# A change to a kernel

A Trainium2 kernel in raw Bass. Each change is traced through the code before it is run; then its result is given, and at the end why.

## The inputs

The reference program's inputs, by name, type and shape:

~~~text
x: float32 [4, 256, 128]
ctx_1024: float32 [4, 1601, 128]
mask_Bx1xSxS2_ff0: float32 [4, 1, 256, 1601]
L0_xattn_Wq: float32 [128, 128]
L0_xattn_bq: float32 [128]
L0_xattn_Wk: float32 [128, 128]
L0_xattn_bk: float32 [128]
L0_xattn_Wv: float32 [128, 128]
L0_xattn_bv: float32 [128]
L0_xattn_Wo: float32 [128, 128]
L0_xattn_bo: float32 [128]
L0_ffn_Wp: float32 [128, 128]
L0_ffn_sim_matrix: float32 [8, 128]
L0_ffn_temperature: float32 []
L0_ffn_W1: float32 [8, 128, 512]
L0_ffn_b1: float32 [8, 512]
L0_ffn_W2: float32 [8, 512, 128]
L0_ffn_b2: float32 [8, 128]
~~~

## The kernel

This version passes the check below. Parts that the changes do not touch are left out, as marked.

~~~python
from contextlib import ExitStack
import concourse.bass as bass
from concourse import mybir
ALU = mybir.AluOpType
ACT = mybir.ActivationFunctionType
AX_X = mybir.AxisListType.X
F32 = mybir.dt.float32
BF16 = mybir.dt.bfloat16
U32 = mybir.dt.uint32
P = 128
LN_EPS = 1e-5
L2_EPS = 1e-12
MASK_SCALE = -1e9
SUM_FLOOR = 1e-36
# ... lines 15 to 20 stand in the diff
    KV = ctx_kv.shape[1]
    E, _, F = W1.shape
    H = 16
    HD = D // H
    HG = 4
# ... lines 26 to 29 left out
    NCH = -(-KV // P)
    KEYS = [min(P, KV - c * P) for c in range(NCH)]
    SLOTS = HG * NCH
    TT = S // P
    NT = B * TT
    FC = F // P
    EF = E * FC
    GW = D + E
    INV_SQRT_D = float(D) ** -0.5
    BANK = 512
    NK4 = -(-NCH // 4)
    NM2 = -(-NCH // 2)
    MB = 3
    before = [("bias", 0, 0)] + [("ctxT", 0, i) for i in range(NK4)] + [("kT", 0, i) for i in range(NK4)] + \
        [("xnT0", 0, i) for i in range(NT // 4)] + [("q", 0, i) for i in range(B * S // BANK)] + \
        [("shift", 0, 0)] + [("v", 0, i) for i in range(NK4)] + [("maskT", 0, i) for i in range(MB)]
# ... lines 46 to 64 stand in the diff
        def psum(name, shape):
            return ctx.enter_context(nc.psum_tensor(name, shape, F32))
        xs = sb("xs", [P, NT, D])
        ctx_nat = sb("ctx_nat", [P, NCH, D])
        mask_nat = sb("mask_nat", [P, MB, TT, 2 * P])
        maskT = sb("maskT", [P, NCH, S])
        ctxT = sb("ctxT", [P, KV])
        kT = sb("kT", [P, KV])
# ... lines 73 to 75 left out
        qstack = sb("qstack", [KROWS, B, PAIRS, 2, S], BF16)
        vals = sb("vals", [P, NCH, H, HD + 1])
        masked = sb("masked", [P, 2, 4 * S])
        probs = sb("probs", [P, 2, 4 * S])
        w1 = sb("w1", [P, E, F])
        w2 = sb("w2", [P, EF, D])
        wq, wk, wv, wp = (sb(n, [P, D]) for n in ("wq", "wk", "wv", "wp"))
        wo = sb("wo", [P, D])
        bv_all, bo_all = sb("bv_all", [P, D]), sb("bo_all", [P, D])
        bias_rows = sb("bias_rows", [EF + 2, D])
        bias_cols = sb("bias_cols", [P, EF + 2])
        b2_rows = sb("b2_rows", [E, D])
        sim_rows = sb("sim_rows", [E, D])
        simT = sb("simT", [P, E])
        tiny = sb("tiny", [P, 16])
# ... lines 91 to 96 left out
        iota8 = sb("iota8", [P, E])
# ... lines 98 to 101 left out
        qs = sb("qs", [P, B * S])
        kmax = sb("kmax", [P, 1])
        ub = sb("ub", [P, S])
        shift = sb("shift", [H, S])
        shift_part = [sb(f"shift_part{i}", [H, S], BF16) for i in range(PARTS)]
        osum = sb("osum", [P, S])
        onat = sb("onat", [P, TT, H, HD])
        onT = sb("onT", [P, S])
        xn2 = sb("xn2", [P, TT, D])
        xn2T = sb("xn2T", [P, S])
        graw = sb("graw", [P, TT, E])
        gsc = sb("gsc", [P, TT, E])
        sumsq = sb("sumsq", [P, TT])
        rnorm = sb("rnorm", [P, TT])
        junk = sb("junk", [P, D])
        top = sb("top", [P, TT, 8])
        topi = sb("topi", [P, TT, 8], U32)
        topf = sb("topf", [P, TT, 8])
        diff = sb("diff", [P, TT])
# ... lines 121 to 123 left out
        comb = sb("comb", [P, TT, E])
        hot = sb("hot", [P, E])
        combT = sb("combT", [E, S])
# ... lines 127 to 131 left out
        hid = sb("hid", [P, HALF * FC, S])
# ... lines 133 to 144 left out
        ffn = [psum(f"ffn{i}", [P, BANK]) for i in range(2)]
# ... lines 146 to 152 left out
        def attempt(ctx, exact):
            steps = list(before)
            at_slot = {(b, slot): [] for b in range(B) for slot in range(SLOTS)}
            for b in range(B):
                own = {(kind, b + rel, part) for _, kind, rel, part in first_batch} if b == 0 else set()
                planned = (first_batch if b == 0 else []) + [s for s in during if (s[1], b + s[2], s[3]) not in own]
                if exact:
                    planned = [(0 if s[1] == "maskT" and s[2] == 0 else s[0],) + s[1:] for s in planned]
                for slot, kind, rel, part in sorted(planned):
                    if 0 <= b + rel < B and (kind, b + rel, part) not in before:
                        at_slot[b, slot].append((len(steps), kind, b + rel, part))
                        steps.append((kind, b + rel, part))
            first_after = len(steps)
            steps += after
            number = {s: n for n, s in enumerate(steps)}
            by_scalar = [sum(k in BY_SCALAR for k, _, _ in steps[:n + 1]) for n in range(len(steps))]
            by_vector = [n + 1 - by_scalar[n] for n in range(len(steps))]
            def sem(name):
                return ctx.enter_context(nc.semaphore(name + ("_exact" if exact else "")))
            x_in, w_in, ctx_in, w1_in, w2_in = (sem(n) for n in ("x_in", "w_in", "ctx_in", "w1_in", "w2_in"))
# ... lines 173 to 199 left out
            xn2_ready = sem("xn2_ready")
            sq_done = sem("sq_done")
            sq_pool = sem("sq_pool")
            rnorm_ready = sem("rnorm_ready")
            diff_ready = sem("diff_ready")
# ... lines 205 to 212 stand in the diff
            fine_ready = sem("fine_ready")
            top_scored, top_masked = sem("top_scored"), sem("top_masked")
# ... lines 215 to 220 stand in the diff
            def _(sp):
                def load_ctx(b):
                    full = (NCH - 1) * P
                    if b > 0:
                        sp.wait_ge(misc_full, number["ctxT", b - 1, NK4 - 1] + 1)
# ... lines 226 to 236 left out
                def stack_keys(b, hg):
                    sp.wait_ge(ksplit_done, b + 1)
                    if b > 0:
                        sp.wait_ge(scored, (b - 1) * SLOTS + (hg + 1) * NCH)
                    for pair in (2 * hg, 2 * hg + 1):
                        for t, (kp, _) in enumerate(TERMS):
# ... lines 243 to 262 left out
                for b in range(B):
                    if b == 0:
                        sp.dma_start(w1[:, :, :], W1.rearrange("e d f -> d e f")).then_inc(w1_in, 16)
                        for hg in range(HG):
                            sp.wait_ge(qs_in[hg], 16 * 2 * len(TERMS))
                        sp.dma_start(w2[:, :, :], W2.rearrange("e (c p) d -> p (e c) d", p=P)).then_inc(w2_in, 16)
# ... lines 269 to 277 left out
                    if b > 0:
                        sp.wait_ge(result_ready, b)
                        sp.dma_start(out[b - 1].rearrange("(t p) d -> p t d", p=P),
                                     xs[:, (b - 1) * TT:b * TT, :]).then_inc(out_done, 16)
                sp.wait_ge(result_ready, B)
                sp.dma_start(out[B - 1].rearrange("(t p) d -> p t d", p=P), xs[:, (B - 1) * TT:, :]).then_inc(out_done, 16)
                sp.wait_ge(out_done, 16 * B)
            @block.gpsimd
            def _(pool):
                chain = [0]
                def link(ins):
                    chain[0] += 1
                    ins.then_inc(pool_step, 1)
                    pool.wait_ge(pool_step, chain[0])
# ... lines 292 to 303 left out
                nc.gpsimd.iota(iota8[:, :], pattern=[[1, E]], base=0, channel_multiplier=0,
# ... lines 305 to 307 left out
                def split_keys(b):
                    pool.wait_ge(act_took, by_scalar[number["kT", b, NK4 - 1]])
                    if b > 0:
                        pool.wait_ge(ks_in[HG - 1], 16 * 2 * len(TERMS) * b)
                    link(nc.gpsimd.tensor_copy(kpart[0][:, :], kT[:, :]))
                    pool.wait_ge(kstat_done, b + 1)
                    link(nc.gpsimd.tensor_tensor(kT[:, :], kT[:, :], kpart[0][:, :], ALU.subtract))
                    link(nc.gpsimd.tensor_copy(kpart[1][:, :], kT[:, :]))
                    nc.gpsimd.tensor_tensor(kpart[2][:, :], kT[:, :], kpart[1][:, :],
                                            ALU.subtract).then_inc(ksplit_done, 1)
                pool.wait_ge(qhalf_ready, 2 * PARTS)
                for hg in range(HG):
                    for pair in (2 * hg, 2 * hg + 1):
                        for t, (_, qp) in enumerate(TERMS):
# ... lines 322 to 324 left out
                nc.gpsimd.tensor_tensor(tiny[0:E, 3:4], tiny[0:E, 2:3], minus_half[0:E, 0:1],
                                        ALU.pow).then_inc(rsim_ready, 1)
                for b in range(B + 1):
# ... lines 328 to 331 left out
                    if b > 0:
                        pool.wait_ge(sq_pool, b + 1)
                        nc.gpsimd.tensor_tensor(rnorm[:, :], sumsq[:, :], minus_half[:, 0:TT],
                                                ALU.pow).then_inc(rnorm_ready, 1)
                    if b + 1 < B:
# ... lines 337 to 351 stand in the diff
                        if steps[m][0] in BY_SCALAR:
                            pe.wait_ge(act_took, by_scalar[m])
                        else:
                            pe.wait_ge(dve_took, by_vector[m])
                    misc = bank_of(n)
                    last = None
                    if kind == "bias":
# ... lines 359 to 361 left out
                    elif kind == "xnT0":
                        pe.wait_ge(xn1_ready, 4 * (i + 1))
                        for j in range(4):
                            c = 4 * i + j
                            last = nc.tensor.transpose(misc[:, j * P:(j + 1) * P], xn1[:, c * D:(c + 1) * D], ident[:, :])
                    elif kind == "q":
# ... lines 368 to 371 left out
                    elif kind == "ctxT":
                        pe.wait_ge(ctx_in, 32 * (b + 1))
                        for j, c in enumerate(range(4 * i, min(4 * i + 4, NCH))):
                            k = KEYS[c]
                            last = nc.tensor.transpose(misc[:, j * P:j * P + k], ctx_nat[0:k, c, :], ident[0:k, 0:k])
                    elif kind == "kT":
                        pe.wait_ge(act_took, by_scalar[number["ctxT", b, NK4 - 1]])
                        k0, k1 = i * BANK, min((i + 1) * BANK, KV)
                        last = nc.tensor.matmul(misc[:, 0:k1 - k0], wk[:, :], ctxT[:, k0:k1], start=True, stop=True)
                    elif kind == "v":
                        if b == 0:
                            pe.wait_ge(w_in, 16 * 8)
                        pe.wait_ge(act_took, by_scalar[number["ctxT", b, NK4 - 1]])
                        for j, c in enumerate(range(4 * i, min(4 * i + 4, NCH))):
                            k = KEYS[c]
                            last = nc.tensor.matmul(misc[0:k, j * P:(j + 1) * P], ctxT[:, c * P:c * P + k], wv[:, :],
                                                    start=True, stop=True)
                    elif kind == "maskT":
                        n4 = b * NM2 + i
                        pe.wait_ge(mask_in[n4 % MB], 16 * (n4 // MB + 1))
                        for j, c in enumerate(range(2 * i, min(2 * i + 2, NCH))):
                            k = KEYS[c]
                            for t in range(TT):
                                at = j * S + t * P
                                last = nc.tensor.transpose(misc[0:k, at:at + P], mask_nat[:, n4 % MB, t, j * P:j * P + k],
                                                           ident[:, :])
                    elif kind == "shift":
                        pe.wait_ge(ub_ready, b + 1)
                        last = nc.tensor.matmul(misc[0:H, 0:S], negblk[:, :], ub[:, :], start=True, stop=True)
                    elif kind == "simT":
                        pe.wait_ge(sn_ready, 1)
                        last = nc.tensor.transpose(misc[:, 0:E], sim_rows[:, :], ident[0:E, 0:E])
                    elif kind == "WpT":
                        last = nc.tensor.transpose(misc[:, 0:D], wp[:, :], ident[:, :])
                    elif kind == "WpSim":
# ... lines 407 to 415 left out
                    elif kind == "onT":
                        pe.wait_ge(dve_took, by_vector[number["oT", b, HG - 1]])
# ... lines 418 to 429 left out
                    elif kind == "gate":
                        pe.wait_ge(dve_took, by_vector[number["xnT", b, 0]])
# ... lines 432 to 438 left out
                    elif kind == "b2":
                        pe.wait_ge(dve_took, by_vector[number["combT", b, 0]])
                        for t in range(TT):
                            last = nc.tensor.matmul(misc[:, t * D:(t + 1) * D], combT[:, t * P:(t + 1) * P],
# ... lines 443 to 459 left out
                def scores(b, hg, ch):
                    g = b * SLOTS + hg * NCH + ch
# ... lines 462 to 488 left out
                def values(g):
                    b, hg, ch = g // SLOTS, g % SLOTS // NCH, g % NCH
                    if ch == 0 and g > 0:
                        pe.wait_ge(pv_taken, g // NCH)
                    pe.wait_ge(exp_done, g + 1)
                    k = KEYS[ch]
                    for j in range(4):
                        last = nc.tensor.matmul(pv[32 * j:32 * j + HD + 1, 0:S], vals[0:k, ch, 4 * hg + j, :],
# ... lines 497 to 525 stand in the diff
                pe.wait_ge(act_took, by_scalar[len(before) - 1])
                pe.wait_ge(dve_took, by_vector[len(before) - 1])
                for b in range(B):
                    for slot in range(SLOTS):
                        g = b * SLOTS + slot
                        for step in at_slot[b, slot]:
                            misc_step(*step)
                        if exact and slot % NCH == 0:
                            largest(b, slot // NCH)
# ... lines 535 to 556 stand in the diff
                    misc = bank_of(n)
                    if kind in BY_SCALAR:
                        act.wait_ge(misc_full, n + 1)
                    if kind == "ctxT":
                        if b > 0 and i == 0:
                            act.wait_ge(misc_full, number["v", b - 1, NK4 - 1] + 1)
                        k0, k1 = i * BANK, min((i + 1) * BANK, KV)
                        nc.scalar.activation(ctxT[:, k0:k1], misc[:, 0:k1 - k0], ACT.Copy).then_inc(act_took, 1)
                    elif kind == "kT":
                        if b > 0 and i == 0:
                            act.wait_ge(ksplit_done, b)
                        elif b == 0 and i == 0:
                            act.wait_ge(dve_took, 1)
                        k0, k1 = i * BANK, min((i + 1) * BANK, KV)
                        nc.scalar.activation(kT[:, k0:k1], misc[:, 0:k1 - k0], ACT.Identity,
                                             bias=bias_cols[:, EF + 1:EF + 2]).then_inc(act_took, 1)
                    elif kind == "maskT":
                        c0, c1 = 2 * i, min(2 * i + 2, NCH)
                        if b > 0:
                            act.wait_ge(masked_done, b * SLOTS - NCH + c1)
                        k = KEYS[c1 - 1]
                        nc.scalar.activation(maskT[0:k, c0:c1, :].rearrange("p c s -> p (c s)"),
                                             misc[0:k, 0:(c1 - c0) * S], ACT.Copy, scale=MASK_SCALE).then_inc(act_took, 1)
                    elif kind == "onT":
                        nc.scalar.activation(onT[:, :], misc[:, 0:S], ACT.Copy).then_inc(act_took, 1)
                    elif kind == "gate":
                        act.wait_ge(misc_full, n + 1)
                        for t in range(TT):
                            nc.scalar.activation(junk[:, :], misc[:, t * GW:t * GW + D], ACT.Square,
                                                 accum_out=sumsq[:, t:t + 1]).then_inc(sq_done, 1)
                            act.wait_ge(sq_done, b * TT + t + 1)
                def weigh(b):
                    act.wait_ge(diff_ready, b + 1)
                    nc.scalar.activation(ediff[:, :], diff[:, :], ACT.Exp).then_inc(ediff_ready, 1)
                def exps(g):
                    k = KEYS[g % NCH]
                    act.wait_ge(masked_done, g + 1)
# ... lines 594 to 611 stand in the diff
                                 (b2_rows[:, :], b2), (sim_rows[:, :], sim), (wp[:, :], Wp), (wo[:, :], Wo),
                                 (tiny[:, 0:1], bass.AP(temp.tensor, temp.offset, [[0, P], [1, 1]]))):
                    act.dma_start(dst, src).then_inc(w_in, 16)
                for n, (kind, b, i) in enumerate(before):
                    misc_step(n, kind, b, i)
                    if kind == "kT" and i == NK4 - 1:
                        act.wait_ge(act_took, by_scalar[n])
                        nc.scalar.activation(kpart[0][:, :], kT[:, :], ACT.Copy).then_inc(kcopy_done, 1)
                    if kind == "q" and i == B * S // BANK - 1:
                        act.wait_ge(qsplit_done, 1)
                        for part in range(PARTS):
                            for a in range(2):
                                nc.scalar.activation(qhalf[part][:, :, a, :],
                                                     qpart[part].rearrange("p (b s) -> p b s", b=B), ACT.Copy,
                                                     scale=half[:, a:a + 1]).then_inc(qhalf_ready, 1)
                    if kind == "shift":
                        act.wait_ge(krest_done, 1)
                        nc.scalar.activation(kpart[1][:, :], kT[:, :], ACT.Copy).then_inc(kcopy_done, 1)
                for b in range(B):
                    for slot in range(SLOTS):
                        for step in at_slot[b, slot]:
# ... lines 633 to 648 stand in the diff
                def link(ins):
                    chain[0] += 1
                    ins.then_inc(dve_step, 1)
                    dve.wait_ge(dve_step, chain[0])
                def moments_of(tile, n):
                    link(nc.vector.bn_stats(stats[:, n, :], tile))
                    link(nc.vector.bn_aggr(moments[:, n, :], stats[:, n, :]))
                def split_keys_first():
                    dve.wait_ge(kcopy_done, 1)
                    dve.wait_ge(kstat_done, 1)
                    nc.vector.tensor_tensor(kT[:, :], kT[:, :], kpart[0][:, :], ALU.subtract).then_inc(krest_done, 1)
                    bound(0)
                    dve.wait_ge(kcopy_done, 2)
                    nc.vector.tensor_tensor(kpart[2][:, :], kT[:, :], kpart[1][:, :],
                                            ALU.subtract).then_inc(ksplit_done, 1)
                def key_extremes(b):
                    dve.wait_ge(act_took, by_scalar[number["kT", b, NK4 - 1]])
                    nc.vector.tensor_reduce(kmax[:, :], kT[:, :], AX_X, ALU.max,
                                            apply_absolute_value=True).then_inc(kstat_done, 1)
                def bound(b):
                    dve.wait_ge(kstat_done, b + 1)
                    link(nc.vector.tensor_scalar(ub[:, :], qs[:, b * S:(b + 1) * S], kmax[:, :], None, ALU.mult))
                    nc.vector.scalar_tensor_tensor(out=ub[:, :], in0=ub[:, :], scalar=-1.0, in1=ub[:, :],
                                                   op0=ALU.mult, op1=ALU.max).then_inc(ub_ready, 1)
                def misc_step(n, kind, b, i):
# ... lines 674 to 681 left out
                    elif kind == "bias":
                        nc.vector.tensor_copy(bias_cols[:, :], misc[:, 0:EF + 2]).then_inc(dve_took, 1)
                    elif kind == "xnT0":
                        nc.vector.tensor_copy(xn1T[:, i * BANK:(i + 1) * BANK], misc[:, :]).then_inc(dve_took, 1)
                    elif kind == "q":
# ... lines 687 to 689 left out
                        nc.vector.tensor_scalar(qs[:, sl], misc[:, :], bias_cols[:, EF:EF + 1], INV_SQRT_D, ALU.add,
                                                ALU.mult).then_inc(dve_took, 1)
                        if i == B * S // BANK - 1:
                            dve.wait_ge(dve_took, by_vector[n])
                            link(nc.vector.tensor_copy(qpart[0], qs[:, :]))
                            link(nc.vector.tensor_tensor(qrest, qs[:, :], qpart[0], ALU.subtract))
                            link(nc.vector.tensor_copy(qpart[1], qrest))
                            nc.vector.tensor_tensor(qpart[2], qrest, qpart[1], ALU.subtract).then_inc(qsplit_done, 1)
                    elif kind == "v":
# ... lines 699 to 702 left out
                        bvv = bass.AP(bvv.tensor, bvv.offset, [list(bvv.ap[0]), [0, w]] + [list(d) for d in bvv.ap[1:]])
                        nc.vector.tensor_tensor(vals[0:k, c0:c1, :, 0:HD],
                                                misc[0:k, 0:w * D].rearrange("p (c h d) -> p c h d", c=w, d=HD),
                                                bvv, ALU.add).then_inc(dve_took, 1)
                    elif kind == "shift":
                        if b > 0:
                            dve.wait_ge(shift_in, 16 * PARTS * b)
                        if exact:
                            nc.vector.memset(shift[:, :], 0.0).then_inc(dve_took, 1)
                        else:
                            nc.vector.tensor_copy(shift[:, :], misc[0:H, 0:S]).then_inc(dve_took, 1)
                        dve.wait_ge(dve_took, by_vector[n])
                        link(nc.vector.tensor_copy(shift_part[0][:, :], shift[:, :]))
                        link(nc.vector.tensor_tensor(shift[:, :], shift[:, :], shift_part[0][:, :], ALU.subtract))
                        link(nc.vector.tensor_copy(shift_part[1][:, :], shift[:, :]))
                        nc.vector.tensor_tensor(shift_part[2][:, :], shift[:, :], shift_part[1][:, :],
                                                ALU.subtract).then_inc(shift_ready, 1)
                    elif kind == "simT":
                        nc.vector.tensor_copy(simT[:, :], misc[:, 0:E]).then_inc(dve_took, 1)
                    elif kind == "WpT":
                        nc.vector.tensor_copy(wg[:, 0:D], misc[:, 0:D]).then_inc(dve_took, 1)
                    elif kind == "WpSim":
                        nc.vector.tensor_copy(wg[:, D:GW], misc[:, 0:E]).then_inc(dve_took, 1)
                    elif kind == "oT":
                        o = misc[:, 0:S].rearrange("p (t r) -> p t r", r=32)
# ... lines 728 to 733 left out
                        r = bass.AP(inv.tensor, inv.offset, [list(d) for d in inv.ap] + [[0, HD]])
                        nc.vector.tensor_tensor(onat[:, :, 4 * i:4 * i + 4, :],
                                                misc[:, 0:S].rearrange("p (t j r) -> p t j r", t=TT, r=32)[:, :, :, 0:HD],
                                                r, ALU.mult).then_inc(dve_took, 1)
                    elif kind == "wo":
                        at = slice(b * TT, (b + 1) * TT)
                        nc.vector.tensor_tensor(xs[:, at, :], xs[:, at, :],
                                                misc[:, 0:TT * D].rearrange("p (t d) -> p t d", t=TT),
                                                ALU.add).then_inc(dve_took, 1)
                        dve.wait_ge(dve_took, by_vector[n])
                        for t in range(TT):
                            moments_of(xs[:, b * TT + t, :], t)
                        nc.vector.tensor_scalar(var_eps[:, 0:TT], moments[:, 0:TT, 1], LN_EPS, None,
                                                ALU.add).then_inc(ve_ready, 1)
                    elif kind == "xnT":
                        nc.vector.tensor_copy(xn2T[:, :], misc[:, 0:S]).then_inc(dve_took, 1)
                    elif kind == "gate":
                        dve.wait_ge(sq_done, TT * (b + 1))
                        nc.vector.tensor_copy(graw[:, :, :], misc[:, 0:TT * GW].rearrange(
                            "p (t g) -> p t g", t=TT)[:, :, D:GW]).then_inc(dve_took, 1)
                        nc.vector.tensor_scalar(sumsq[:, :], sumsq[:, :], L2_EPS ** 2, None, ALU.max).then_inc(sq_pool, 1)
                    elif kind == "combT":
# ... lines 756 to 761 stand in the diff
                def normalise(b):
                    dve.wait_ge(rstd_ready, b + 2)
                    for t in range(TT):
                        last = nc.vector.tensor_scalar(xn2[:, t, :], xs[:, b * TT + t, :], moments[:, t, 0:1],
                                                       rstd[:, t:t + 1], ALU.subtract, ALU.mult)
# ... lines 767 to 781 stand in the diff
                    link(nc.vector.reciprocal(p1[:, :], den[:, :]))
                    link(nc.vector.tensor_tensor(p2[:, :], ediff[:, :], p1[:, :], ALU.mult))
                    for t in range(TT):
                        link(nc.vector.tensor_scalar(hot[:, :], iota8[:, :], topf[:, t, 0:1], p1[:, t:t + 1],
                                                     ALU.is_equal, ALU.mult))
                        link(nc.vector.tensor_scalar(comb[:, t, :], iota8[:, :], topf[:, t, 1:2], p2[:, t:t + 1],
                                                     ALU.is_equal, ALU.mult))
                        link(nc.vector.tensor_tensor(comb[:, t, :], comb[:, t, :], hot[:, :], ALU.add))
                    dve.sem_inc(comb_ready, 1)
                def norm_sim():
                    link(nc.vector.reciprocal(tiny[:, 1:2], tiny[:, 0:1]))
                    link(nc.vector.tensor_tensor(junk[0:E, :], sim_rows[:, :], sim_rows[:, :], ALU.mult))
                    link(nc.vector.tensor_reduce(tiny[0:E, 4:5], junk[0:E, :], AX_X, ALU.add))
                    nc.vector.tensor_scalar(tiny[0:E, 2:3], tiny[0:E, 4:5], L2_EPS ** 2, None,
                                            ALU.max).then_inc(sq_pool, 1)
                    bov = bass.AP(bo_all[:, :].tensor, bo_all[:, :].offset,
                                  [list(bo_all[:, :].ap[0]), [0, NT], [1, D]])
                    dve.wait_ge(xn1_ready, NT)
                    link(nc.vector.tensor_tensor(xs[:, :, :], xs[:, :, :], bov, ALU.add))
                def scale_sim():
                    dve.wait_ge(rsim_ready, 1)
                    nc.vector.tensor_scalar(sim_rows[:, :], sim_rows[:, :], tiny[0:E, 3:4], None,
                                            ALU.mult).then_inc(sn_ready, 1)
                def masked_scores(scores, half_, ch):
                    k = KEYS[ch]
                    m = maskT[0:k, ch, :]
                    m4 = bass.AP(m.tensor, m.offset, [list(m.ap[0]), [0, 4], list(m.ap[1])])
                    return nc.vector.tensor_tensor(masked[0:k, half_, :].rearrange("p (h s) -> p h s", h=4),
                                                   scores[0:k, :].rearrange("p (h s) -> p h s", h=4), m4, ALU.add)
# ... lines 811 to 816 left out
                def add_mask(g):
                    b, ch = g // SLOTS, g % NCH
                    k = KEYS[ch]
                    dve.wait_ge(scored, g + 1)
                    if g % SLOTS < NCH:
# ... lines 822 to 825 left out
                    if exact:
                        link(last)
                        last = nc.vector.tensor_tensor(masked[0:k, g % 2, :], masked[0:k, g % 2, :], top_rows[0:k, :],
                                                       ALU.subtract)
                    last.then_inc(masked_done, 1)
                def largest(b, hg):
# ... lines 832 to 849 left out
                    nc.vector.tensor_copy(masked[:, 0, :].rearrange("p (j k) -> p j k", k=P),
                                          bass.AP(tops.tensor, tops.offset, [list(d) for d in tops.ap] + [[0, P]])
                                          ).then_inc(top_spread, 1)
                    dve.wait_ge(top_back, hgn + 1)
                    link(nc.vector.tensor_copy(top_rows[:, :], score[1][:, :]))
                    dve.sem_inc(top_taken, 1)
                def take_values(hgn):
                    dve.wait_ge(pv_done, (hgn + 1) * NCH)
# ... lines 858 to 875 stand in the diff
                for n in range(NT):
                    nc.vector.bn_stats(stats[:, n, :], xs[:, n, :]).then_inc(dve_step, 1)
                chain[0] += NT
                for n in range(NT):
# ... lines 880 to 883 left out
                nc.vector.tensor_scalar(var_eps[:, :], moments[:, :, 1], LN_EPS, None, ALU.add).then_inc(ve_ready, 1)
                misc_step(0, *steps[0])
                dve.wait_ge(consts, 3)
                link(nc.vector.tensor_scalar(negblk[:, :], blk[:, :], -1.0, None, ALU.mult))
                for a in range(2):
                    link(nc.vector.tensor_reduce(half[:, a:a + 1], blk[:, :].rearrange("p (h a) -> p a h", a=2)[:, a, :],
                                                 AX_X, ALU.add))
                dve.wait_ge(rstd_ready, 1)
                for n in range(NT):
                    nc.vector.tensor_scalar(xn1[:, n * D:(n + 1) * D], xs[:, n, :], moments[:, n, 0:1],
                                            rstd[:, n:n + 1], ALU.subtract, ALU.mult).then_inc(xn1_ready, 1)
                for n, (kind, b, i) in enumerate(before):
                    if kind == "shift":
# ... lines 897 to 903 left out
                for b in range(B):
                    for slot in range(SLOTS):
                        g = b * SLOTS + slot
                        if slot % NCH == LAG and g > LAG:
                            take_values(g // NCH - 1)
                        for step in at_slot[b, slot]:
                            misc_step(*step)
                        if exact and slot % NCH == 0:
                            largest(b, slot // NCH)
                        add_mask(g)
                        if b == 0 and slot == 12:
# ... lines 915 to 935 stand in the diff
                    if steps[n][0] == "verdict":
                        judge()
# ... lines 938 to 950 stand in the diff
        redo = nc.values_load(verdict[0:1, 0:1], min_val=0, max_val=1)
        with nc.If(redo != 0):
            with ExitStack() as own:
                attempt(own, True)
# ... lines 955 to 957 left out
def kernel(**inputs):
# ... lines 959 to 964 left out
    for name in _INS:
# ... lines 966 to 969 left out
        args.append(nc.dram_tensor(f"in_{name}_dram", a.shape, _mybir.dt.from_np(a.dtype), kind="ExternalInput").ap())
    shape = inputs["x"].shape
    args.append(nc.dram_tensor("out_0_dram", shape, _mybir.dt.float32, kind="ExternalOutput").ap())
# ... lines 973 to 975 left out
~~~

## The check

Each version is built for the chip and then run in the instruction-level simulator with its race detector on. The run must end, and the outputs must be finite and agree with the reference within bounds. A version can fail by a data race, a semaphore race, a deadlock, NaN or inf, wrong values, a read of memory that it has not written, or a refusal by the build. The simulator fills memory that was never written with NaN and refuses most reads of bytes that still belong to an earlier tile.

## Change 1, to the kernel above

~~~diff
--- before.py
+++ after.py
@@ -15,6 +15,13 @@
 SUM_LEAST, SUM_MOST = 1e-25, 1e30
 PARTS = 3
 TERMS = [(0, 0), (0, 1), (0, 2), (1, 0), (1, 1), (2, 0)]
+UP_SLOTS = [14, 15, 15, 16, 17, 18, 19, 20]
+GELU_SLOTS = [21, 39]
+DVE_PARTS = (0,)
+CHOOSE_SLOTS = [18, 19]
+WEIGH_SLOT = 21
+MIXED_SLOTS = [22, 23, 24, 25, 26, 27, 28, 29, 30, 31, 32, 33, 34, 35, 36, 37]
+DOWN_SLOTS = [40, 41, 42, 43, 45, 46, 48, 49]
 LAG = 2
 def layer(nc, x, ctx_kv, mask, Wq, bq, Wk, bk, Wv, bv, Wo, bo, Wp, sim, temp, W1, b1, W2, b2, out):
     B, S, D = x.shape
@@ -46,19 +53,37 @@
     first_batch = [(i, "maskT", 0, MB + i) for i in range(NM2 - MB)] + \
         [(27, "simT", 0, 0), (29, "WpT", 0, 0), (32, "WpSim", 0, 0)]
     during = [(0, "maskT", 0, 5), (1, "v", 0, 2), (2, "maskT", 0, 6), (3, "v", 0, 3), (4, "oT", -1, 3), (5, "ctxT", 1, 0), (6, "onT", -1, 0),
-              (7, "ctxT", 1, 1), (8, "wo", -1, 0), (9, "ctxT", 1, 2), (10, "ctxT", 1, 3), (11, "xnT", -1, 0),
-              (12, "kT", 1, 0), (13, "gate", -1, 0), (14, "kT", 1, 1), (15, "kT", 1, 2), (16, "kT", 1, 3),
-              (17, "combT", -1, 0), (18, "oT", 0, 0), (19, "b2", -1, 0), (24, "shift", 1, 0), (31, "oT", 0, 1),
+              (7, "ctxT", 1, 1), (8, "wo", -1, 0), (9, "ctxT", 1, 2), (10, "ctxT", 1, 3), (11, "kT", 1, 0),
+              (12, "xnT", -1, 0), (13, "kT", 1, 1), (14, "gate", -1, 0), (16, "kT", 1, 2), (17, "kT", 1, 3),
+              (23, "combT", -1, 0), (18, "oT", 0, 0), (25, "b2", -1, 0), (27, "shift", 1, 0), (31, "oT", 0, 1),
               (42, "maskT", 1, 0), (43, "oT", 0, 2), (44, "maskT", 1, 1), (46, "maskT", 1, 2),
               (47, "v", 1, 0), (48, "maskT", 1, 3), (50, "maskT", 1, 4), (51, "v", 1, 1)]
     after = [("oT", B - 1, 3), ("verdict", 0, 0), ("onT", B - 1, 0), ("wo", B - 1, 0), ("xnT", B - 1, 0), ("gate", B - 1, 0),
              ("combT", B - 1, 0), ("b2", B - 1, 0)]
     BY_SCALAR = ("ctxT", "kT", "maskT", "onT")
     HALF = E // 2
-    UPS = HALF * FC // 2
-    DOWNS = HALF * TT
-    BURST = [20, 36]
-    DOWN = [21, 37]
+    UPE = FC // 2
+    unit_at = {slot: [] for slot in range(SLOTS)}
+    first_half = [("up", 0, e, i) for e in range(HALF) for i in range(UPE)]
+    mixed = [("down", 0, 0, t) for t in range(TT)]
+    for e in range(HALF):
+        if e + 1 < HALF:
+            mixed += [("down", 0, e + 1, t) for t in range(TT)]
+        mixed += [("up", 1, e, i) for i in range(UPE)]
+    last_half = [("down", 1, e, t) for e in range(HALF) for t in range(TT)]
+    for units, slots in ((first_half, UP_SLOTS), (mixed, MIXED_SLOTS), (last_half, DOWN_SLOTS)):
+        for unit, slot in zip(units, slots, strict=True):
+            unit_at[slot].append(unit)
+    order = first_half + mixed + last_half
+    place = {unit: n for n, unit in enumerate(order)}
+    reader = ["down" if u[0] == "down" else "pre_dve" if u[3] in DVE_PARTS else "pre_act" for u in order]
+    read_with = [sum(r == reader[n] for r in reader[:n + 1]) for n in range(len(order))]
+    per_batch = {r: reader.count(r) for r in ("down", "pre_dve", "pre_act")}
+    def read_count(b, unit):
+        return b * per_batch[reader[place[unit]]] + read_with[place[unit]]
+    b2_slot = next(slot for slot, kind, _, _ in during if kind == "b2")
+    downs_before_b2 = sum(u[0] == "down" for slot in range(b2_slot) for u in unit_at[slot])
+    UNITS, DOWNS = len(order), per_batch["down"]
     with ExitStack() as ctx:
         def sb(name, shape, dt=F32):
             return ctx.enter_context(nc.sbuf_tensor(name, shape, dt))
@@ -205,8 +230,10 @@
             ediff_ready = sem("ediff_ready")
             comb_ready = sem("comb_ready")
             ffn_full = sem("ffn_full")
+            pre_dve, pre_act = sem("pre_dve"), sem("pre_act")
             gelu_done = sem("gelu_done")
             down_taken = sem("down_taken")
+            read_out = {"down": down_taken, "pre_dve": pre_dve, "pre_act": pre_act}
             result_ready = sem("result_ready")
             sn_ready = sem("sn_ready")
             rsim_ready = sem("rsim_ready")
@@ -215,6 +242,13 @@
             top_turned, top_reduced = sem("top_turned"), sem("top_reduced")
             top_spread, top_back, top_taken = sem("top_spread"), sem("top_back"), sem("top_taken")
             block = ctx.enter_context(nc.Block())
+            def wait_for_pre(engine, b, unit):
+                engine.wait_ge(ffn_full, b * UNITS + place[unit] + 1)
+                _, h, e, _ = unit
+                if h == 1:
+                    engine.wait_ge(ffn_full, b * UNITS + place["down", 0, e, TT - 1] + 1)
+                elif b > 0:
+                    engine.wait_ge(ffn_full, (b - 1) * UNITS + place["down", 1, e, TT - 1] + 1)
             def rows(a, rep):
                 return bass.AP(a.tensor, a.offset, [[0, rep]] + [list(d) for d in a.ap])
             @block.sync
@@ -337,15 +371,6 @@
                         split_keys(b + 1)
             @block.tensor
             def _(pe):
-                ffn_uses = [0]
-                ffn_owner = []
-                def ffn_bank():
-                    n = ffn_uses[0]
-                    ffn_uses[0] += 1
-                    if n >= 2:
-                        who, count = ffn_owner[n - 2]
-                        pe.wait_ge(gelu_done if who == "gelu" else down_taken, count)
-                    return ffn[n % 2]
                 def misc_step(n, kind, b, i):
                     m = used_before(n)
                     if m is not None:
@@ -497,29 +522,31 @@
                                                 probs[0:k, g % 2, j * S:(j + 1) * S], start=(ch == 0),
                                                 stop=(ch == NCH - 1), tile_position=(0, 32 * j))
                     last.then_inc(pv_done, 1)
-                def up(b, h):
-                    if b == 0 and h == 0:
-                        pe.wait_ge(w1_in, 16)
-                    for i in range(0, HALF * FC, 2):
-                        bank = ffn_bank()
+                def ffn_unit(b, unit):
+                    kind, h, e, part = unit
+                    n = b * UNITS + place[unit]
+                    if n >= 2:
+                        was = order[(n - 2) % UNITS]
+                        pe.wait_ge(read_out[reader[place[was]]], read_count((n - 2) // UNITS, was))
+                    bank = ffn[n % 2]
+                    if kind == "up":
+                        if n == 0:
+                            pe.wait_ge(w1_in, 16)
                         for j in range(2):
-                            e, c = h * HALF + (i + j) // FC, (i + j) % FC
-                            last = nc.tensor.matmul(bank[:, j * S:(j + 1) * S], w1[:, e, c * P:(c + 1) * P], xn2T[:, :],
+                            c = 2 * part + j
+                            last = nc.tensor.matmul(bank[:, j * S:(j + 1) * S],
+                                                    w1[:, h * HALF + e, c * P:(c + 1) * P], xn2T[:, :],
                                                     start=True, stop=True)
-                        last.then_inc(ffn_full, 1)
-                        ffn_owner.append(("gelu", (2 * b + h) * UPS + i // 2 + 1))
-                def down(b, h, u):
-                    e, t = u // TT, u % TT
-                    if u == 0:
-                        pe.wait_ge(gelu_done, (2 * b + h + 1) * UPS)
-                        if b == 0 and h == 0:
+                    else:
+                        if part == 0:
+                            pe.wait_ge(gelu_done, (2 * b + h) * HALF + e + 1)
+                        if b == 0 and h == 0 and e == 0:
                             pe.wait_ge(w2_in, 16)
-                    bank = ffn_bank()
-                    for c in range(FC):
-                        last = nc.tensor.matmul(bank[:, 0:D], hid[:, e * FC + c, t * P:(t + 1) * P],
-                                                w2[:, (h * HALF + e) * FC + c, :], start=(c == 0), stop=(c == FC - 1))
+                        for c in range(FC):
+                            last = nc.tensor.matmul(bank[:, 0:D], hid[:, e * FC + c, part * P:(part + 1) * P],
+                                                    w2[:, (h * HALF + e) * FC + c, :], start=(c == 0),
+                                                    stop=(c == FC - 1))
                     last.then_inc(ffn_full, 1)
-                    ffn_owner.append(("down", (2 * b + h) * DOWNS + u + 1))
                 for n, (kind, b, i) in enumerate(before):
                     misc_step(n, kind, b, i)
                     pe.wait_ge(zeroed, 1)
@@ -535,22 +562,18 @@
                         scores(b, slot // NCH, slot % NCH)
                         if g >= LAG:
                             values(g - LAG)
-                        for h in range(2):
-                            if b > 0 and slot == BURST[h]:
-                                up(b - 1, h)
-                            if b > 0 and slot in range(DOWN[h], DOWN[h] + 2 * DOWNS, 2):
-                                down(b - 1, h, (slot - DOWN[h]) // 2)
+                        if b > 0:
+                            for unit in unit_at[slot]:
+                                ffn_unit(b - 1, unit)
                 for g in range(B * SLOTS - LAG, B * SLOTS):
                     values(g)
                 for n in range(first_after, len(steps)):
                     misc_step(n, *steps[n])
                     if steps[n][0] == "gate":
-                        up(B - 1, 0)
-                for u in range(DOWNS):
-                    down(B - 1, 0, u)
-                up(B - 1, 1)
-                for u in range(DOWNS):
-                    down(B - 1, 1, u)
+                        for unit in first_half:
+                            ffn_unit(B - 1, unit)
+                for unit in mixed + last_half:
+                    ffn_unit(B - 1, unit)
             @block.scalar
             def _(act):
                 def misc_step(n, kind, b, i):
@@ -594,18 +617,22 @@
                     if g >= 2:
                         act.wait_ge(pv_done, g - 1)
                     nc.scalar.activation(probs[0:k, g % 2, :], masked[0:k, g % 2, :], ACT.Exp).then_inc(exp_done, 1)
-                def gelus(b, h):
-                    if b > 0 or h > 0:
-                        act.wait_ge(ffn_full, (2 * b + h) * (UPS + DOWNS))
-                    for n in range(UPS):
-                        use = (2 * b + h) * (UPS + DOWNS) + n
-                        act.wait_ge(ffn_full, use + 1)
-                        for j in range(2):
-                            i = 2 * n + j
-                            k = h * HALF * FC + i
-                            last = nc.scalar.activation(hid[:, i, :], ffn[use % 2][:, j * S:(j + 1) * S], ACT.Gelu,
-                                                        bias=bias_cols[:, k:k + 1])
-                        last.then_inc(gelu_done, 1)
+                def hidden(b, unit):
+                    _, h, e, part = unit
+                    wait_for_pre(act, b, unit)
+                    for j in range(2):
+                        c = e * FC + 2 * part + j
+                        k = h * HALF * FC + c
+                        last = nc.scalar.activation(hid[:, c, :],
+                                                    ffn[(b * UNITS + place[unit]) % 2][:, j * S:(j + 1) * S],
+                                                    ACT.Identity, bias=bias_cols[:, k:k + 1])
+                    last.then_inc(pre_act, 1)
+                def gelu(b, h, e):
+                    for part in range(UPE):
+                        unit = ("up", h, e, part)
+                        act.wait_ge(read_out[reader[place[unit]]], read_count(b, unit))
+                    layer_e = hid[:, e * FC:(e + 1) * FC, :].rearrange("p c s -> p (c s)")
+                    nc.scalar.activation(layer_e, layer_e, ACT.Gelu).then_inc(gelu_done, 1)
                 act.dma_start(xs[:, :, :], x.rearrange("b (t p) d -> p (b t) d", p=P)).then_inc(x_in, 16)
                 act.dma_start(wq[:, :], Wq).then_inc(q_in, 16)
                 for dst, src in ((wv[:, :], Wv), (bv_all[:, :], rows(bv, P)), (bo_all[:, :], rows(bo, P)),
@@ -633,16 +660,24 @@
                             misc_step(*step)
                         if b * SLOTS + slot > 0:
                             exps(b * SLOTS + slot - 1)
-                        if b > 0 and slot == 15:
+                        if b > 0 and slot == WEIGH_SLOT:
                             weigh(b - 1)
-                        if b > 0 and slot in BURST:
-                            gelus(b - 1, BURST.index(slot))
+                        if b > 0:
+                            for unit in unit_at[slot]:
+                                if reader[place[unit]] == "pre_act":
+                                    hidden(b - 1, unit)
+                        if b > 0 and slot in GELU_SLOTS:
+                            for e in range(HALF):
+                                gelu(b - 1, GELU_SLOTS.index(slot), e)
                 exps(B * SLOTS - 1)
                 for n in range(first_after, len(steps)):
                     misc_step(n, *steps[n])
                 weigh(B - 1)
-                gelus(B - 1, 0)
-                gelus(B - 1, 1)
+                for h, units in enumerate((first_half, mixed)):
+                    for unit in units:
+                        if reader[place[unit]] == "pre_act":
+                            hidden(B - 1, unit)
+                            gelu(B - 1, unit[1], unit[2])
             @block.vector
             def _(dve):
                 chain = [0]
@@ -756,6 +791,9 @@
                         nc.vector.tensor_copy(combT[:, :], misc[0:E, 0:S]).then_inc(dve_took, 1)
                     elif kind == "b2":
                         at = slice(b * TT, (b + 1) * TT)
+                        so_far = b * DOWNS if b == B - 1 else b * DOWNS + downs_before_b2
+                        if so_far > 0:
+                            dve.wait_ge(down_taken, so_far)
                         nc.vector.tensor_tensor(xs[:, at, :], xs[:, at, :],
                                                 misc[:, 0:TT * D].rearrange("p (t d) -> p t d", t=TT),
                                                 ALU.add).then_inc(dve_took, 1)
@@ -767,15 +805,17 @@
                         if t < TT - 1:
                             link(last)
                     last.then_inc(xn2_ready, 1)
-                def choose(b):
-                    dve.wait_ge(rnorm_ready, b + 1)
-                    for t in range(TT):
-                        link(nc.vector.tensor_scalar(gsc[:, t, :], graw[:, t, :], rnorm[:, t:t + 1], tiny[:, 1:2],
-                                                     ALU.mult, ALU.mult))
-                        link(nc.vector.max(top[:, t, :], gsc[:, t, :]))
-                        link(nc.vector.max_index(topi[:, t, :], top[:, t, :], gsc[:, t, :]))
-                    link(nc.vector.tensor_copy(topf[:, :, :], topi[:, :, :]))
-                    nc.vector.tensor_tensor(diff[:, :], top[:, :, 1], top[:, :, 0], ALU.subtract).then_inc(diff_ready, 1)
+                def choose(b, t):
+                    if t == 0:
+                        dve.wait_ge(rnorm_ready, b + 1)
+                    link(nc.vector.tensor_scalar(gsc[:, t, :], graw[:, t, :], rnorm[:, t:t + 1], tiny[:, 1:2],
+                                                 ALU.mult, ALU.mult))
+                    link(nc.vector.max(top[:, t, :], gsc[:, t, :]))
+                    link(nc.vector.max_index(topi[:, t, :], top[:, t, :], gsc[:, t, :]))
+                    if t == TT - 1:
+                        link(nc.vector.tensor_copy(topf[:, :, :], topi[:, :, :]))
+                        nc.vector.tensor_tensor(diff[:, :], top[:, :, 1], top[:, :, 0],
+                                                ALU.subtract).then_inc(diff_ready, 1)
                 def combine(b):
                     dve.wait_ge(ediff_ready, b + 1)
                     link(nc.vector.tensor_scalar(den[:, :], ediff[:, :], 1.0, None, ALU.add))
@@ -858,18 +898,29 @@
                     if hgn > 0:
                         dve.wait_ge(misc_full, number["oT", (hgn - 1) // HG, (hgn - 1) % HG] + 1)
                     nc.vector.tensor_copy(osum[:, :], pv[:, 0:S]).then_inc(pv_taken, 1)
-                def take_down(b, h, u):
-                    e, t = h * HALF + u // TT, u % TT
-                    use = (2 * b + h) * (UPS + DOWNS) + UPS + u
-                    dve.wait_ge(ffn_full, use + 1)
-                    taken = (2 * b + h) * DOWNS + u
-                    if h == 0 and u == 0:
+                def hidden(b, unit):
+                    _, h, e, part = unit
+                    wait_for_pre(dve, b, unit)
+                    k = (h * HALF + e) * FC + 2 * part
+                    bias = bias_cols[:, k:k + 2]
+                    bias = bass.AP(bias.tensor, bias.offset, [list(d) for d in bias.ap] + [[0, S]])
+                    nc.vector.tensor_tensor(hid[:, e * FC + 2 * part:e * FC + 2 * part + 2, :],
+                                            ffn[(b * UNITS + place[unit]) % 2][:, :].rearrange(
+                                                "p (c s) -> p c s", c=2), bias, ALU.add).then_inc(pre_dve, 1)
+                def take_down(b, unit):
+                    _, h, e, t = unit
+                    n = b * UNITS + place[unit]
+                    dve.wait_ge(ffn_full, n + 1)
+                    taken = read_count(b, unit) - 1
+                    if b == B - 1 or taken >= b * DOWNS + downs_before_b2:
                         dve.wait_ge(dve_took, by_vector[number["b2", b, 0]])
                     if taken > 0:
                         dve.wait_ge(down_taken, taken)
                     n2 = b * TT + t
-                    nc.vector.scalar_tensor_tensor(out=xs[:, n2, :], in0=ffn[use % 2][:, 0:D], scalar=comb[:, t, e:e + 1],
-                                                   in1=xs[:, n2, :], op0=ALU.mult, op1=ALU.add).then_inc(down_taken, 1)
+                    g_e = h * HALF + e
+                    nc.vector.scalar_tensor_tensor(out=xs[:, n2, :], in0=ffn[n % 2][:, 0:D],
+                                                   scalar=comb[:, t, g_e:g_e + 1], in1=xs[:, n2, :],
+                                                   op0=ALU.mult, op1=ALU.add).then_inc(down_taken, 1)
                 link(nc.vector.memset(vals[:, :, :, HD:HD + 1], 1.0))
                 nc.vector.memset(pv[:, :], 0.0).then_inc(zeroed, 1)
                 dve.wait_ge(x_in, 16)
@@ -915,21 +966,23 @@
                             norm_sim()
                         if b == 0 and slot == 25:
                             scale_sim()
-                        if b + 1 < B and slot == 20:
+                        if b + 1 < B and slot == 21:
                             key_extremes(b + 1)
                             bound(b + 1)
                         if b > 0:
                             if slot == 10:
                                 normalise(b - 1)
-                            if slot == 14:
-                                choose(b - 1)
-                            if slot == 16:
+                            if slot in CHOOSE_SLOTS:
+                                choose(b - 1, CHOOSE_SLOTS.index(slot))
+                            if slot == WEIGH_SLOT:
                                 combine(b - 1)
-                            for h in range(2):
-                                if slot in range(DOWN[h], DOWN[h] + 2 * DOWNS, 2):
-                                    take_down(b - 1, h, (slot - DOWN[h]) // 2)
+                            for unit in unit_at[slot]:
+                                if reader[place[unit]] == "down":
+                                    take_down(b - 1, unit)
+                                elif reader[place[unit]] == "pre_dve":
+                                    hidden(b - 1, unit)
                     if b > 0:
-                        dve.wait_ge(down_taken, b * E * TT)
+                        dve.wait_ge(down_taken, b * DOWNS)
                         dve.sem_inc(result_ready, 1)
                 take_values(B * HG - 1)
                 for n in range(first_after, len(steps)):
@@ -938,13 +991,19 @@
                     if steps[n][0] == "xnT":
                         normalise(B - 1)
                     if steps[n][0] == "combT":
-                        choose(B - 1)
+                        for unit in first_half:
+                            if reader[place[unit]] == "pre_dve":
+                                hidden(B - 1, unit)
+                        for t in range(TT):
+                            choose(B - 1, t)
                         combine(B - 1)
                     misc_step(n, *steps[n])
-                for h in range(2):
-                    for u in range(DOWNS):
-                        take_down(B - 1, h, u)
-                dve.wait_ge(down_taken, B * E * TT)
+                for unit in mixed + last_half:
+                    if reader[place[unit]] == "down":
+                        take_down(B - 1, unit)
+                    elif reader[place[unit]] == "pre_dve":
+                        hidden(B - 1, unit)
+                dve.wait_ge(down_taken, B * DOWNS)
                 dve.sem_inc(result_ready, 1)
         with ExitStack() as own:
             attempt(own, False)
~~~

### Trace

1. The diff, hunk by hunk.
- Constants: slot lists for the feed-forward units, `DVE_PARTS = (0,)`, `CHOOSE_SLOTS`, `WEIGH_SLOT`.
- `during`: kT, xnT, gate, combT, b2 and shift move slots. New tables are `unit_at`, `order`, `place`, `reader`, `read_with`, `per_batch`; `downs_before_b2` is a new count.
- Semaphores `pre_dve` and `pre_act`; dictionary `read_out`; helper `wait_for_pre`.
- PE: `ffn_bank`, `up` and `down` become `ffn_unit` on `ffn[n % 2]`; loop and tail issue units.
- ACT: `gelus` becomes `hidden` (Identity into `hid`) and an in-place `gelu`; loop and tail change.
- DVE: `b2` gains a wait, `choose` is split by `t`, `hidden` is new, `take_down` is renumbered; loop and tail change.

2. Sizes. `zip(..., strict=True)` needs 8, 16 and 8 units. `maskT` part 6 and `oT` 2 at slot 43 (after `take_values`) fit NCH = 13, SLOTS = 52. Two S columns fill a 512 bank, so S = 256 and TT = 2. Then HALF*UPE = 8 and TT*HALF + 8 = 16 give HALF = 4, UPE = 2, FC = 4, E = 8. The order is: places 0..7 `up 0`; 8..11 downs of e = 0 and 1; 12, 13 `up 1 0`; 14, 15 down; 16, 17 up; 18, 19 down; 20..23 up; 24..31 last downs. UNITS = 32, with 16 down, 8 pre_dve and 8 pre_act. The lists match.

3. Does a bank get overwritten before it is read? `pe.wait_ge(read_out[reader[place[was]]], read_count((n - 2) // UNITS, was))` names the reader of unit n-2. For n = 2: pre_dve >= 1. For n = 3: pre_act >= 1. For n = 32: unit 30 is the 15th down, down_taken >= 15. Readers wait for `ffn_full` at n + 1, and the Trainium skill (TensorE page) states that matmuls complete in program order. The banks are guarded.

4. `hid` reuse. `up 1 e` overwrites what `down 0 e` read; place 12 exceeds place 9, and `wait_for_pre` asks for both counts. `gelu` waits for both parts' counts, one from each engine, and `down` waits for gelu_done (2b+h)*4+e+1. No access is left unordered.

5. New operand on DVE: `ffn` viewed as [P,2,256] in PSUM, bias [P,2] with a zero-step S in SBUF, output `hid` in SBUF. There is one PSUM input, the shapes match and everything is F32. ACT's gelu takes 1024 elements from SBUF to SBUF. Both are legal. `bias_cols` is written by step 0 and later dve_took waits cover it.

6. `xn2T` at unit 0, slot 14: the gate step in the same slot runs first on PE with `pe.wait_ge(dve_took, by_vector[number["xnT", b, 0]])`. It is ready, in the tail too, where the units follow gate.

7. xs updates around b2. b2 sits at slot 25; downs fall at slots 22, 23 and 24, so `downs_before_b2` = 3. b2 waits down_taken >= 16b+3, already issued by DVE. A take with index >= 3 waits for b2. In the tail, b2 waits for 16(B-1) and every take waits for b2. Values and order agree.

8. Progress in the steady loop. Unit 0 is read by DVE at slot 14, units 1 and 2 are issued at 15, unit 1 is read by ACT at 15 after `exps`, and unit 3 is issued at 16. choose runs at 18 and 19; ACT reaches weigh at 21, when every pre_act read of the first half is already behind it; combine at 21 gets ediff. Gelus at 21 precede the first down at 22; those at 39 follow the last up at 37. combT at 23 follows combine. kT part 3 at 17 precedes key_extremes at 21, and shift at 27 follows it. No cycle appears here.

9. The tail, batch B-1. PE after gate: `for unit in first_half: ffn_unit(B - 1, unit)`. ACT: all remaining misc steps, then `weigh(B - 1)`, and only afterwards `hidden`. DVE at combT: first `hidden` for the pre_dve units, then `choose(B - 1, t)` and `combine`. Does ACT's first hidden depend on something that depends on it? With the batch base 32(B-1) left out:
- PE issues units 0 and 1; their waits name last-half downs of batch B-2, already taken.
- DVE reads unit 0, pre_dve = 8(B-1)+1. PE issues unit 2. DVE reads unit 2.
- PE unit 3 waits for unit 1's reader. `("up",0,0,1)` has part 1, so it is `pre_act`, count 8(B-1)+1. The loop leaves pre_act at 8(B-1).
- ACT would supply that count in `hidden`, but stands in weigh at `act.wait_ge(diff_ready, b + 1)`, needing B. The loop gave B-1.
- The Bth diff_ready comes from choose with t = 1, after DVE's hidden for units 4 and 6.
- DVE's hidden for unit 4 waits `ffn_full` at base + 5. PE has completed base + 3 and is held before unit 3.

10. Could anything break this ring? pre_act is incremented only in ACT's `hidden`, and diff_ready only in `choose`. ACT runs its stream in order, so weigh cannot be passed. The gate's own work on ACT lies before weigh and completes, so it does not help. Units 3 and 1 share `ffn[1]`, and only two banks exist. The left-out lines within the tail loops concern the verdict and misc kinds; the weigh-before-hidden order is printed whole. The ring PE -> ACT -> DVE -> PE stands.

11. Weighing. The steady loop, banks, `hid` reuse and xs order close. The tail ring depends on no timing: every schedule of the first attempt ends with PE waiting for pre_act, ACT for diff_ready and DVE for ffn_full. No earlier fault was found. The forecast is a deadlock in the last batch's feed-forward tail.

Verdict before the run: it deadlocks (chance of passing: 3 in 100).

### Result

The version deadlocked.

~~~text
DeadlockException: Deadlock detected!
simulate(): machine quiescent with 41 timeline(s) still parked — deadlock:
  core 0 I-3204: parked on SemWait { wait: SyncWait { sync_type: semaphore, id: 152, ant_name: Some("pre_act"), wait_mode: sem_ge_imm, wait_value: Some(25), wait_reg: None }, receive_overhead_ns: 29 }
  core 0 I-369: parked on SemWait { wait: SyncWait { sync_type: semaphore, id: 155, ant_name: Some("result_ready"), wait_mode: sem_ge_imm, wait_value: Some(4), wait_reg: None }, receive_overhead_ns: 0 }
  core 0 I-4330: parked on SemWait { wait: SyncWait { sync_type: semaphore, id: 147, ant_name: Some("diff_ready"), wait_mode: sem_ge_imm, wait_value: Some(4), wait_reg: None }, receive_overhead_ns: 8 }
[cut]
~~~

## Trying a fix

Step 9 found this ring. With B = 4, `pre_act` 25 is PE's wait before unit 3 (8 * 3 + 1), `diff_ready` 4 is ACT in `weigh(B - 1)`, and `result_ready` 4 is the sync engine's final wait. The list is cut before DVE's wait. A repair must let ACT read the first half before `weigh`.

~~~diff
--- before.py
+++ after.py
@@ -673,6 +673,7 @@
                 for n in range(first_after, len(steps)):
                     misc_step(n, *steps[n])
-                weigh(B - 1)
                 for h, units in enumerate((first_half, mixed)):
+                    if h == 1:
+                        weigh(B - 1)
                     for unit in units:
                         if reader[place[unit]] == "pre_act":
~~~

ACT now supplies `pre_act` 25 to 28 before asking for `diff_ready` 4, so PE issues all eight first units, DVE passes its four `hidden` calls, and `choose` releases `weigh`. The early gelus wait only for counts of units already reachable. `combine`, combT and b2 follow, then the mixed units in the same order on all engines. No count changes. What remains is a race or wrong value in the tail that the deadlock hid; the bank and `hid` waits appear to cover it. Chance of passing: 88 in 100.

The patched version passed the check.

The run confirms that the tail ring is gone and that nothing it hid fails the check; the patched version was not run on a chip. The patch cures the fault. In the tail it puts `combine` after the early gelus. The "must" in "A repair must let ACT read the first half before `weigh`" is false: running `choose` before DVE's `hidden` loop would also break the ring. "Final wait" is false: `sp.wait_ge(out_done, 16 * B)` follows.

## Why change 1 failed

The rule comes from the code: each engine's stream passes its waits in order, so a wait must not precede the work that its own release depends on. In the earlier kernel a batch's `choose` and `combine` preceded all of that batch's feed-forward work on DVE, and ACT alone read the up results. A chip would hang too (not run): the Trainium skill's page on debugging hangs lists unsatisfiable semaphore waits as a cause.

The trace in hindsight. The forecast was right. Step 9 decided it, following PE, ACT and DVE through the tail to the three waits. One clause, in step 10, is false. It speaks of "the left-out lines within the tail loops", but with the diff the tail loops of PE, ACT and DVE are printed whole; the left-out lines lie in functions they call. The ring does not rest on that clause. The result confirms the PE and ACT waits. The pass of the patched version supports steps 3 to 8 on the steady loop, in the simulator only.

To carry over. When work that one engine did alone is divided between two engines sharing a ring of banks, walk the last batch's tail separately from the loop. Check that neither reader puts its share of the ring behind a wait for a signal that the other engine sends only after its own share, when the two shares feed each other through the banks.
